# Attention setup: the constant rows of `k2` are written by GpSimd instead of VectorE, with a new handoff semaphore

A Trainium2 kernel in raw Bass, reviewed for correctness before it was run.

## The reference

~~~python
import numpy as np
import jax
import jax.numpy as jnp
def _softmax(x, axis=-1):
    return jax.nn.softmax(x, axis=axis)
def _gelu(x):
    return jax.nn.gelu(x, approximate=True)
def _silu(x):
    return jax.nn.silu(x)
def _sigmoid(x):
    return jax.nn.sigmoid(x)
def _layernorm(x, axis=-1, eps=1e-05):
    m = jnp.mean(x, axis=axis, keepdims=True)
    v = jnp.var(x, axis=axis, keepdims=True)
    return (x - m) / jnp.sqrt(v + eps)
def _scatter_add(tgt, idx, src, axis=0):
    return tgt.at[idx].add(src)
def _segment_sum(src, seg, n):
    return jax.ops.segment_sum(src, seg, n)
kernel_name = 'mk_gnn_ffn_d1_gnn_r8_986ba8'
def setup_inputs(seed: int=0):
    np.random.seed(seed)
    _w = jnp.asarray
    def _rec_inputs():
        import jax
        import jax.numpy as jnp
        _gk = jax.random.key(seed)
        x = -0.0001126 + 1 * jax.random.normal(jax.random.fold_in(_gk, 1), (1250, 768), jnp.float32)
        src = jax.random.randint(jax.random.fold_in(_gk, 2), (40000,), 0, 1250, jnp.int32)
        dst = jax.random.randint(jax.random.fold_in(_gk, 3), (40000,), 0, 1250, jnp.int32)
        _o = jnp.argsort(dst, stable=True)
        src = src[_o]
        dst = dst[_o]
        return (x, src, dst)
    x, src, dst = _rec_inputs()
    def _L0_gnn_setup():
        import jax, jax.numpy as jnp
        import numpy as np
        N_NODES = 1250
        N_EDGES = 20000
        NEG_SLOPE = 0.2
        def _gat_layer(x, src, dst, W, a_src, a_dst, bias, concat):
            N = x.shape[0]
            H, C = a_src.shape
            h = (x @ W).reshape(N, H, C)
            al_s = jnp.einsum('nhc,hc->nh', h, a_src)
            al_d = jnp.einsum('nhc,hc->nh', h, a_dst)
            e = jax.nn.leaky_relu(al_s[src] + al_d[dst], NEG_SLOPE)
            m = jax.ops.segment_max(e, dst, num_segments=N)
            ex = jnp.exp(e - m[dst])
            denom = jax.ops.segment_sum(ex, dst, num_segments=N)
            alpha = ex / (denom[dst] + 1e-16)
            msg = h[src] * alpha[:, :, None]
            out = jax.ops.segment_sum(msg, dst, num_segments=N)
            out = out.reshape(N, H * C) if concat else out.mean(axis=1)
            return out + bias
        key = jax.random.key(seed)
        ks = jax.random.split(key, 10)
        in_dim, hid, out_dim, heads = (768, 512, 768, 4)
        x = jax.random.normal(ks[0], (N_NODES, in_dim), dtype=jnp.float32)
        edge_index = jax.random.randint(ks[1], (2, N_EDGES), 0, N_NODES, dtype=jnp.int64)
        g = lambda k, shape, fan: jax.random.normal(k, shape, jnp.float32) / np.sqrt(fan)
        return {'x': x, 'edge_index': edge_index, 'W1': g(ks[2], (in_dim, heads * hid), in_dim), 'att_src1': g(ks[3], (heads, hid), hid), 'att_dst1': g(ks[4], (heads, hid), hid), 'b1': jnp.zeros((heads * hid,), jnp.float32), 'W2': g(ks[5], (heads * hid, out_dim), heads * hid), 'att_src2': g(ks[6], (1, out_dim), out_dim), 'att_dst2': g(ks[7], (1, out_dim), out_dim), 'b2': jnp.zeros((out_dim,), jnp.float32)}
    _L0_gnn_all = _L0_gnn_setup()
    _L0_gnn_in = {k: v for k, v in _L0_gnn_all.items() if k in ('W1', 'att_src1', 'att_dst1', 'b1', 'W2', 'att_src2', 'att_dst2', 'b2')}
    del _L0_gnn_all
    def _L0_ffn_setup():
        import jax, jax.numpy as jnp
        import numpy as np
        DIM = 768
        FF = 384
        E = 8
        K = 2
        H = 12
        HD = DIM // H
        LN_EPS = 1e-05
        def _layernorm(x, g, b):
            m = jnp.mean(x, axis=-1, keepdims=True)
            v = jnp.var(x, axis=-1, keepdims=True)
            return (x - m) * jax.lax.rsqrt(v + LN_EPS) * g + b
        def _attention(x, Wqkv, Wproj):
            B, T, D = x.shape
            qkv = (x @ Wqkv).reshape(B, T, 3, H, HD)
            q, k, v = (qkv[:, :, 0], qkv[:, :, 1], qkv[:, :, 2])
            scores = jnp.einsum('bqhd,bkhd->bhqk', q, k) * jnp.float32(HD) ** (-0.5)
            attn = jax.nn.softmax(scores, axis=-1)
            out = jnp.einsum('bhqk,bkhd->bqhd', attn, v).reshape(B, T, D)
            return out @ Wproj
        def _moe(x, Wrouter, W1, W2):
            B, T, D = x.shape
            xf = x.reshape(-1, D)
            N = xf.shape[0]
            logits = xf @ Wrouter
            topk_w, topk_idx = jax.lax.top_k(logits, K)
            topk_w = jax.nn.softmax(topk_w.astype(jnp.float32), axis=-1).astype(x.dtype)
            we = jnp.zeros((N, E), x.dtype).at[jnp.arange(N)[:, None], topk_idx].add(topk_w)
            def body(acc, expert):
                W1e, W2e, we_e = expert
                h = jax.nn.gelu(xf @ W1e, approximate=False)
                return (acc + we_e[:, None] * (h @ W2e), None)
            out, _ = jax.lax.scan(body, jnp.zeros_like(xf), (W1, W2, we.T))
            return out.reshape(B, T, D)
        key = jax.random.key(seed)
        ks = jax.random.split(key, 7)
        B, T = (4, 1024)
        init = lambda k, shape, fan: jax.random.normal(k, shape, jnp.float32) * fan ** (-0.5)
        return {'x': jax.random.normal(ks[0], (B, T, DIM), jnp.float32), 'Wqkv': init(ks[1], (DIM, 3 * DIM), DIM), 'Wproj': init(ks[2], (DIM, DIM), DIM), 'Wrouter': init(ks[3], (DIM, E), DIM), 'W1': init(ks[4], (E, DIM, FF), DIM), 'W2': init(ks[5], (E, FF, DIM), FF), 'ln1_g': jnp.ones((DIM,), jnp.float32), 'ln1_b': jnp.zeros((DIM,), jnp.float32), 'ln2_g': jnp.ones((DIM,), jnp.float32), 'ln2_b': jnp.zeros((DIM,), jnp.float32)}
    _L0_ffn_all = _L0_ffn_setup()
    _L0_ffn_in = {k: v for k, v in _L0_ffn_all.items() if k in ('Wqkv', 'Wproj', 'Wrouter', 'W1', 'W2', 'ln1_g', 'ln1_b', 'ln2_g', 'ln2_b')}
    del _L0_ffn_all
    return {'x': x, 'src': src, 'dst': dst, 'L0_gnn_W1': _L0_gnn_in['W1'], 'L0_gnn_att_src1': _L0_gnn_in['att_src1'], 'L0_gnn_att_dst1': _L0_gnn_in['att_dst1'], 'L0_gnn_b1': _L0_gnn_in['b1'], 'L0_gnn_W2': _L0_gnn_in['W2'], 'L0_gnn_att_src2': _L0_gnn_in['att_src2'], 'L0_gnn_att_dst2': _L0_gnn_in['att_dst2'], 'L0_gnn_b2': _L0_gnn_in['b2'], 'L0_ffn_Wqkv': _L0_ffn_in['Wqkv'], 'L0_ffn_Wproj': _L0_ffn_in['Wproj'], 'L0_ffn_Wrouter': _L0_ffn_in['Wrouter'], 'L0_ffn_W1': _L0_ffn_in['W1'], 'L0_ffn_W2': _L0_ffn_in['W2'], 'L0_ffn_ln1_g': _L0_ffn_in['ln1_g'], 'L0_ffn_ln1_b': _L0_ffn_in['ln1_b'], 'L0_ffn_ln2_g': _L0_ffn_in['ln2_g'], 'L0_ffn_ln2_b': _L0_ffn_in['ln2_b']}
def reference(x, src, dst, L0_gnn_W1, L0_gnn_att_src1, L0_gnn_att_dst1, L0_gnn_b1, L0_gnn_W2, L0_gnn_att_src2, L0_gnn_att_dst2, L0_gnn_b2, L0_ffn_Wqkv, L0_ffn_Wproj, L0_ffn_Wrouter, L0_ffn_W1, L0_ffn_W2, L0_ffn_ln1_g, L0_ffn_ln1_b, L0_ffn_ln2_g, L0_ffn_ln2_b):
    import jax
    import jax.numpy as jnp
    def _L0_gnn_ref(x, edge_index, W1, att_src1, att_dst1, b1, W2, att_src2, att_dst2, b2):
        import jax, jax.numpy as jnp
        import numpy as np
        N_NODES = 1250
        N_EDGES = 20000
        NEG_SLOPE = 0.2
        def _gat_layer(x, src, dst, W, a_src, a_dst, bias, concat):
            N = x.shape[0]
            H, C = a_src.shape
            h = (x @ W).reshape(N, H, C)
            al_s = jnp.einsum('nhc,hc->nh', h, a_src)
            al_d = jnp.einsum('nhc,hc->nh', h, a_dst)
            e = jax.nn.leaky_relu(al_s[src] + al_d[dst], NEG_SLOPE)
            m = jax.ops.segment_max(e, dst, num_segments=N)
            ex = jnp.exp(e - m[dst])
            denom = jax.ops.segment_sum(ex, dst, num_segments=N)
            alpha = ex / (denom[dst] + 1e-16)
            msg = h[src] * alpha[:, :, None]
            out = jax.ops.segment_sum(msg, dst, num_segments=N)
            out = out.reshape(N, H * C) if concat else out.mean(axis=1)
            return out + bias
        N = x.shape[0]
        loops = jnp.arange(N, dtype=edge_index.dtype)
        src = jnp.concatenate([edge_index[0], loops])
        dst = jnp.concatenate([edge_index[1], loops])
        h = jax.nn.elu(_gat_layer(x, src, dst, W1, att_src1, att_dst1, b1, concat=True))
        out = _gat_layer(h, src, dst, W2, att_src2, att_dst2, b2, concat=False)
        return out
    def _L0_ffn_ref(x, Wqkv, Wproj, Wrouter, W1, W2, ln1_g, ln1_b, ln2_g, ln2_b):
        import jax, jax.numpy as jnp
        import numpy as np
        DIM = 768
        FF = 384
        E = 8
        K = 2
        H = 12
        HD = DIM // H
        LN_EPS = 1e-05
        def _layernorm(x, g, b):
            m = jnp.mean(x, axis=-1, keepdims=True)
            v = jnp.var(x, axis=-1, keepdims=True)
            return (x - m) * jax.lax.rsqrt(v + LN_EPS) * g + b
        def _attention(x, Wqkv, Wproj):
            B, T, D = x.shape
            qkv = (x @ Wqkv).reshape(B, T, 3, H, HD)
            q, k, v = (qkv[:, :, 0], qkv[:, :, 1], qkv[:, :, 2])
            scores = jnp.einsum('bqhd,bkhd->bhqk', q, k) * jnp.float32(HD) ** (-0.5)
            attn = jax.nn.softmax(scores, axis=-1)
            out = jnp.einsum('bhqk,bkhd->bqhd', attn, v).reshape(B, T, D)
            return out @ Wproj
        def _moe(x, Wrouter, W1, W2):
            B, T, D = x.shape
            xf = x.reshape(-1, D)
            N = xf.shape[0]
            logits = xf @ Wrouter
            topk_w, topk_idx = jax.lax.top_k(logits, K)
            topk_w = jax.nn.softmax(topk_w.astype(jnp.float32), axis=-1).astype(x.dtype)
            we = jnp.zeros((N, E), x.dtype).at[jnp.arange(N)[:, None], topk_idx].add(topk_w)
            def body(acc, expert):
                W1e, W2e, we_e = expert
                h = jax.nn.gelu(xf @ W1e, approximate=False)
                return (acc + we_e[:, None] * (h @ W2e), None)
            out, _ = jax.lax.scan(body, jnp.zeros_like(xf), (W1, W2, we.T))
            return out.reshape(B, T, D)
        x = x + _attention(_layernorm(x, ln1_g, ln1_b), Wqkv, Wproj)
        x = x + _moe(_layernorm(x, ln2_g, ln2_b), Wrouter, W1, W2)
        return x
    edge_index = jnp.stack([src, dst])
    x = x + _L0_gnn_ref(_layernorm(x, axis=-1), edge_index, L0_gnn_W1, L0_gnn_att_src1, L0_gnn_att_dst1, L0_gnn_b1, L0_gnn_W2, L0_gnn_att_src2, L0_gnn_att_dst2, L0_gnn_b2)
    x = x + _L0_ffn_ref(_layernorm(x, axis=-1)[None], L0_ffn_Wqkv, L0_ffn_Wproj, L0_ffn_Wrouter, L0_ffn_W1, L0_ffn_W2, L0_ffn_ln1_g, L0_ffn_ln1_b, L0_ffn_ln2_g, L0_ffn_ln2_b)[0]
    return x
_drawn_inputs = setup_inputs
def setup_inputs(seed=0):
    import zlib
    import numpy as np
    out = dict(_drawn_inputs(seed))
    spreads = {'L0_gnn_b1': (0.0, 0.1),
     'L0_gnn_b2': (0.0, 0.1),
     'L0_ffn_ln1_g': (1.0, 0.2),
     'L0_ffn_ln1_b': (0.0, 0.1),
     'L0_ffn_ln2_g': (1.0, 0.2),
     'L0_ffn_ln2_b': (0.0, 0.1)}
    factors = {'L0_gnn_att_dst1': 3.044, 'L0_gnn_att_src2': 2.742, 'L0_gnn_att_dst2': 7.268}
    for name, (base, spread) in spreads.items():
        noise = np.random.default_rng([zlib.crc32(name.encode()), seed]).standard_normal(out[name].shape)
        drawn = base * np.exp(spread * noise) if base else spread * noise
        out[name] = jnp.asarray(drawn.astype(out[name].dtype))
    for name, factor in factors.items():
        out[name] = (out[name] * factor).astype(out[name].dtype)
    return out
~~~

## The kernel before

This version passed the check below.

Parts that the change does not touch are left out, as marked.

~~~python
from contextlib import ExitStack
import numpy as np
import concourse.bass as bass
from concourse import mybir
DT = mybir.dt
F32, F16, BF16, I32, U16 = DT.float32, DT.float16, DT.bfloat16, DT.int32, DT.uint16
ALU = mybir.AluOpType
ACT = mybir.ActivationFunctionType
AX = mybir.AxisListType
P = 128
N = 1250
NT = -(-N // P)
NPAD = NT * P
LAST = N - (NT - 1) * P
D = 768
DC = D // P
HID, HEADS = 512, 4
HC = HID * HEADS // P
EDGES = 40000
FF, EXPERTS = 384, 8
FC = FF // P
TOP = 2
SLOT_TILES = (TOP * N + EXPERTS * (P - 1)) // P
ATT_HEADS, HD = 12, 64
PAIRS = ATT_HEADS // 2
EPS = 1e-5
SLOPE = 0.2
WSCALE = 64.0
NO_EDGE = -1e30
WIDE = 2 * -(-N // 6)
BLOCKS = [(0, WIDE), (WIDE, (N - WIDE) // 2), (WIDE + (N - WIDE) // 2, N - WIDE - (N - WIDE) // 2)]
DHALF = D // 2
# ... lines 33 to 36 left out
def sbuf(nc, scope, name, shape, dtype):
    return scope.enter_context(nc.sbuf_tensor(name, shape, dtype))
def semaphore(nc, scope, name):
    sem = scope.enter_context(nc.semaphore(name))
# ... lines 41 to 57 left out
def constants(nc, s):
    with ExitStack() as scope:
        zeroed = semaphore(nc, scope, "c_zeroed")
        ident_done = semaphore(nc, scope, "c_ident_done")
        block = scope.enter_context(nc.Block())
        @block.gpsimd
        def _(pool):
            pool.memset(s.ident[:, :], 0.0).then_inc(zeroed, 1)
            pool.wait_ge(zeroed, 1)
            pool.affine_select(out=s.ident[:, :], in_=s.ident[:, :], compare_op=ALU.not_equal, fill=1.0,
                               base=0, pattern=[[-1, P]], channel_multiplier=1).then_inc(ident_done, 1)
# ... lines 69 to 75 left out
def norm_transpose(nc, s, tag, x, out_norm, xt, twice=False, gain=None, bias=None, loaded=None,
# ... lines 77 to 79 left out
    with ExitStack() as scope:
        sb = lambda name, shape, dtype: sbuf(nc, scope, f"{tag}_{name}", shape, dtype)
        sem = lambda name: semaphore(nc, scope, f"{tag}_{name}")
# ... lines 83 to 214 left out
TILE_E = 125
GROUP = 10
TILES_E = EDGES // TILE_E
GROUPS_E = TILES_E // GROUP
WIN = 48
KEYS = NT * WIN
CT_COLS = NPAD + WIN
def count_edges(nc, s, x, x_loaded):
    POOL_TILES = (1, 3, 4, 6, 8, 9)
    chunks = [(0, P), (P, P), (2 * P, TILES_E - 2 * P)]
    with ExitStack() as scope:
        sb = lambda name, shape, dtype: sbuf(nc, scope, f"e_{name}", shape, dtype)
        sem = lambda name: semaphore(nc, scope, f"e_{name}")
# ... lines 228 to 300 left out
        def _(dve):
# ... lines 302 to 385 left out
            STEPS = 7
            ones_column = s.ones[:, 0:1]
            E_ = TILE_E
# ... lines 389 to 490 left out
def project_nodes(nc, s, tag, xt, weights, w32, w_loaded, att_src, att_dst, heads, h_hi, h_lo, attention, load_xt=None):
# ... lines 492 to 494 left out
    with ExitStack() as scope:
        sb = lambda name, shape, dtype: sbuf(nc, scope, f"{tag}_{name}", shape, dtype)
        sem = lambda name: semaphore(nc, scope, f"{tag}_{name}")
# ... lines 498 to 575 left out
def edge_maxima(nc, s, tag, heads, attention, source02, offsets, offsets_b=None):
    with ExitStack() as scope:
        sb = lambda name, shape, dtype: sbuf(nc, scope, f"{tag}_{name}", shape, dtype)
        sem = lambda name: semaphore(nc, scope, f"{tag}_{name}")
# ... lines 580 to 723 left out
class EdgeWeights:
    KP = NT // 2
    SLOTS = 4
    def __init__(self, nc, s, scope, tag, units, width, attention, source02, offsets, off_places, in_psum,
# ... lines 728 to 735 left out
        self.offsets_spread = semaphore(nc, scope, f"{tag}_offsets_spread")
        self.upper_ready = semaphore(nc, scope, f"{tag}_upper_ready")
        self.score_ready = semaphore(nc, scope, f"{tag}_score_ready")
        self.exp_ready = semaphore(nc, scope, f"{tag}_exp_ready")
        self.weight_ready = semaphore(nc, scope, f"{tag}_weight_ready")
        self.hi_ready = semaphore(nc, scope, f"{tag}_hi_ready")
        self.lo_ready = semaphore(nc, scope, f"{tag}_lo_ready")
# ... lines 743 to 790 left out
def aggregate_heads(nc, s, attention, source02, offsets, h_hi, h_lo, bias, scratch_hi, scratch_lo, ahead):
    units = [(j, block) for j in range(HEADS) for block in BLOCKS]
    HCC = HID // P
    chunks = len(units) * HCC
    with ExitStack() as scope:
        sb = lambda name, shape, dtype: sbuf(nc, scope, f"g1_{name}", shape, dtype)
        sem = lambda name: semaphore(nc, scope, f"g1_{name}")
        def off_places(u):
            return [s.ps[2 * (u % 2) + i][:, 0:units[u][1][1]] for i in range(2)]
        DEN, AGG = s.ps[4], (s.ps[5], s.ps[6], s.ps[7])
# ... lines 801 to 941 left out
def project_hidden(nc, s, weights, w32, w_loaded, att_src, att_dst, scratch_hi, scratch_lo, h_hi, h_lo, attention):
    with ExitStack() as scope:
        sb = lambda name, shape, dtype: sbuf(nc, scope, f"p2_{name}", shape, dtype)
        sem = lambda name: semaphore(nc, scope, f"p2_{name}")
# ... lines 946 to 960 left out
        EARLY_BANKS = 4
# ... lines 962 to 1043 left out
def aggregate_nodes(nc, s, attention, source02, offsets_b, h_hi, h_lo, x_dram, bias, x1, x1_stats, x1_dram):
    units = [(0, (at, min(256, N - at))) for at in range(0, N, 256)]
    with ExitStack() as scope:
        sb = lambda name, shape, dtype: sbuf(nc, scope, f"g2_{name}", shape, dtype)
        sem = lambda name: semaphore(nc, scope, f"g2_{name}")
# ... lines 1049 to 1059 left out
        added = sem("added")
        kept = sem("kept")
        block = scope.enter_context(nc.Block())
        @block.sync
        def _(sp):
            sp.dma_start(b2[:, :], bias.rearrange("(a d) -> a d", a=1).to_broadcast([P, D])).then_inc(loaded, 16)
            sp.wait_ge(pads_zeroed, 1)
            load_nodes(sp, x1, x_dram, loaded)
            for t in range(NT):
                sp.wait_ge(added, 2 * (t + 1))
                sp.dma_start(x1_dram[t * P:t * P + rows(t), :], x1[0:rows(t), t, :]).then_inc(kept, 16)
            sp.wait_ge(kept, 16 * NT)
        @block.scalar
        def _(act):
            for n in range(weights.steps + 2):
                if n < weights.steps:
                    weights.act_upper(act, n)
                if 0 <= n - 1 < weights.steps:
                    weights.act_exp(act, n - 1)
                if 0 <= n - 2:
                    weights.act_hi(act, n - 2, summed, 2)
        @block.vector
        def _(dve):
            def finish(t):
                r = rows(t)
                lead, tail = s.ps[2 + 2 * (t % 3)], s.ps[3 + 2 * (t % 3)]
                dve.wait_ge(summed, t + 1)
                dve.reciprocal(inverse[0:r, t:t + 1], tail[0:r, DHALF:DHALF + 1]).then_inc(inverse_ready, 1)
                dve.wait_ge(inverse_ready, t + 1)
                for half, bank in ((0, lead), (1, tail)):
                    cols = slice(half * DHALF, (half + 1) * DHALF)
                    dve.scalar_tensor_tensor(out=x1[0:r, t, cols], in0=bank[0:r, 0:DHALF],
                                             scalar=inverse[0:r, t:t + 1], in1=x1[0:r, t, cols], op0=ALU.mult,
                                             op1=ALU.add).then_inc(added, 1)
                for half in range(2):
                    dve.wait_ge(added, 2 * t + half + 1)
                    dve.bn_stats(x1_stats[:, t, half, :], x1[:, t, half * DHALF:(half + 1) * DHALF])
            dve.memset(x1[96:P, NT - 1, :], 0.0).then_inc(pads_zeroed, 1)
            for n in range(weights.steps + 1):
                if n < weights.steps:
                    weights.dve_score(dve, n)
                if n >= 1:
                    weights.dve_weight(dve, n - 1)
                if n == EdgeWeights.KP:
                    dve.wait_ge(loaded, 48)
                    for t in range(NT):
                        dve.tensor_tensor(x1[0:rows(t), t, :], x1[0:rows(t), t, :], b2[0:rows(t), :], ALU.add
                                          ).then_inc(based, 1)
                    dve.wait_ge(based, NT)
                u, q = divmod(n, EdgeWeights.KP)
                if 2 <= u < len(units) and q == 1:
                    finish(2 * u - 3)
                if 1 <= u < len(units) and q == 3:
                    finish(2 * u - 2)
            for t in range(NT - 3, NT):
                finish(t)
        @block.gpsimd
        def _(pool):
            for n in range(weights.steps):
                weights.pool_lo(pool, n)
        @block.tensor
        def _(pe):
            for t in range(NT):
                u, at = t // 2, (t % 2) * P
                r = rows(t)
                if t % 2 == 0:
                    pe.wait_ge(weights.lo_ready, EdgeWeights.KP * (u + 1))
                if t >= 3:
                    pe.wait_ge(added, 2 * (t - 2))
                lead, tail = s.ps[2 + 2 * (t % 3)], s.ps[3 + 2 * (t % 3)]
                for half, bank in ((0, lead), (1, tail)):
                    cols = slice(half * DHALF, (half + 1) * DHALF + half)
                    out = bank[0:r, 0:DHALF + half]
                    for k in range(NT):
                        ins = pair_product(pe, out, weights.hi[:, u % 2, k, at:at + r],
                                           weights.lo[:, u % 2, k, at:at + r], h_hi[:, k, cols], h_lo[:, k, cols],
                                           k == 0, k == NT - 1)
                ins.then_inc(summed, 1)
def load_qkv(eng, w32, w_qkv, i, m, sem):
    eng.dma_start(w32[:, (3 * i + m) % 2, :, :], w_qkv[:, m * D + i * P:m * D + (i + 1) * P]
                  .rearrange("(k p) n -> p k n", p=P)).then_inc(sem, 16)
def attend(nc, s, xt, w_qkv, w32, w_loaded, out_hi, out_lo):
    SLOTS = len(BLOCKS) * NT
    WIDTH = [512, 512, NPAD - 1024]
    scale = float(HD) ** -0.5
    todo = [[("qk", m, g)] for m in range(2) for g in range(3)]
    QK_JOBS = len(todo)
    maxima_jobs = [("max", hd, t, g) for hd in range(2) for t in range(NT) for g in range(3)]
    MAX_SLOTS = SLOTS - QK_JOBS - 4
    V_TILES = 2
    V_AT = (1, 3, 5, 7, 9)
    for n in range(MAX_SLOTS):
        count = -(-len(maxima_jobs) // (MAX_SLOTS - n))
        todo.append([maxima_jobs.pop(0) for _ in range(count)])
        if n in V_AT:
            todo[-1].insert(0, ("v", 2, V_AT.index(n)))
    todo += [[], [("row", 0)], [("row", 1), ("row", 2)], []]
    jobs = [job for slot_jobs in todo for job in slot_jobs]
    JOBS = len(jobs)
    plan = [[jobs.index(job) for job in slot_jobs] for slot_jobs in todo]
    LAST_MAX = max(n for n, job in enumerate(jobs) if job[0] == "max")
    LAST_V = max(n for n, job in enumerate(jobs) if job[0] == "v")
    act_jobs = [n for n, job in enumerate(jobs) if job[0] != "max"]
    SPLIT_SLOTS = {9: 0, 13: 1, 19: 2}
    RING = 4
    with ExitStack() as scope:
        sb = lambda name, shape, dtype: sbuf(nc, scope, f"a_{name}", shape, dtype)
        sem = lambda name: semaphore(nc, scope, f"a_{name}")
        w_hi = sb("w_hi", [P, 3, DC, P], F16)
        w_lo = sb("w_lo", [P, 3, DC, P], F16)
        q1, q2, k1, k2 = (sb(name, [P, 2, 2, NPAD], F16) for name in ("q1", "q2", "k1", "k2"))
        v_hi = sb("v_hi", [P, 2, NT, P], F16)
        v_lo = sb("v_lo", [P, 2, NT, P], F16)
        maxima = sb("maxima", [P, 2 * NT, 3], F32)
        greatest = sb("greatest", [P, 2, NT], F32)
        stack = sb("stack", [P, NT, P], F16)
        work = sb("work", [P, RING, 2, 512], F32)
        p_hi = sb("p_hi", [P, RING, 2, 512], F16)
        p_lo = sb("p_lo", [P, RING, 2, 512], F16)
        inverse = sb("inverse", [P, 512], F32)
        value = sb("value", [P, 2, 512], F32)
        zeroed = sem("zeroed")
        stacks_zeroed = sem("stacks_zeroed")
        w_hi_ready = sem("w_hi_ready")
        w_lo_ready = sem("w_lo_ready")
        job_product = sem("job_product")
        job_act = sem("job_act")
        job_dve = sem("job_dve")
        maxima_ready = sem("maxima_ready")
        scores_ready = sem("scores_ready")
        exp_ready = sem("exp_ready")
        hi_ready = sem("hi_ready")
        lo_ready = [sem(f"lo_ready{i}") for i in range(2)]
        pv_done = sem("pv_done")
        den_copied = sem("den_copied")
        acc_copied = sem("acc_copied")
        inverse_ready = sem("inverse_ready")
        value_ready = sem("value_ready")
        out_hi_ready = sem("out_hi_ready")
        out_lo_ready = sem("out_lo_ready")
        ACC, DEN = s.ps[4], s.ps[5]
        blocks_done = PAIRS * len(BLOCKS)
        block = scope.enter_context(nc.Block())
        def slot(n):
            i, r = divmod(n, SLOTS)
            b, k = divmod(r, NT)
            return i, b, k, BLOCKS[b][0], BLOCKS[b][1], rows(k)
        def pools(n):
            i, r = divmod(n, SLOTS)
            if i == PAIRS - 1:
                return n % 2 == 1
            return r % 4 != 0 if QK_JOBS <= r < QK_JOBS + MAX_SLOTS else r % 3 == 2
        def job_bank(i, n):
            return s.ps[6 + (i * JOBS + n) % 2]
        def act_count(i, n):
            return i * len(act_jobs) + sum(m <= n for m in act_jobs)
        def wait_lo(eng, n):
            eng.wait_ge(lo_ready[pools(n)], sum(pools(m) == pools(n) for m in range(n + 1)))
        def split_weights(eng, n):
            i, b, k, at, w, r = slot(n)
            eng.wait_ge(hi_ready, n + 1)
            eng.tensor_tensor(p_lo[0:r, n % RING, :, 0:w], work[0:r, n % RING, :, 0:w], p_hi[0:r, n % RING, :, 0:w],
                              ALU.subtract).then_inc(lo_ready[pools(n)], 1)
        def copy_den(act, nb):
            w = BLOCKS[nb % len(BLOCKS)][1]
            act.wait_ge(pv_done, NT * (nb + 1))
            if nb >= 1:
                act.wait_ge(value_ready, nb)
            act.activation(inverse[:, 0:w], DEN[:, 0:w], ACT.Copy).then_inc(den_copied, 1)
        def copy_acc(dve, nb):
            w = BLOCKS[nb % len(BLOCKS)][1]
            dve.wait_ge(pv_done, NT * (nb + 1))
            if nb >= 2:
                dve.wait_ge(out_lo_ready, nb - 1)
            dve.tensor_copy(value[:, nb % 2, 0:w], ACC[:, 0:w]).then_inc(acc_copied, 1)
        def finish_hi(act, nb):
            i, b = divmod(nb, len(BLOCKS))
            at, w = BLOCKS[b]
            act.wait_ge(value_ready, nb + 1)
            act.activation(out_hi[:, i, at:at + w], value[:, nb % 2, 0:w], ACT.Copy).then_inc(out_hi_ready, 1)
        def finish_value(dve, nb):
            w = BLOCKS[nb % len(BLOCKS)][1]
            dve.wait_ge(den_copied, nb + 1)
            dve.reciprocal(inverse[:, 0:w], inverse[:, 0:w]).then_inc(inverse_ready, 1)
            dve.wait_ge(inverse_ready, nb + 1)
            dve.wait_ge(acc_copied, nb + 1)
            dve.tensor_tensor(value[:, nb % 2, 0:w], value[:, nb % 2, 0:w], inverse[:, 0:w], ALU.mult
                              ).then_inc(value_ready, 1)
        def finish_lo(dve, nb):
            i, b = divmod(nb, len(BLOCKS))
            at, w = BLOCKS[b]
            dve.wait_ge(out_hi_ready, nb + 1)
            dve.tensor_tensor(out_lo[:, i, at:at + w], value[:, nb % 2, 0:w], out_hi[:, i, at:at + w], ALU.subtract
                              ).then_inc(out_lo_ready, 1)
        @block.sync
        def _(sp):
            for n in range(3 * PAIRS):
                i, m = divmod(n, 3)
                if n < 2:
                    continue
                sp.wait_ge(w_lo_ready, n - 1)
                load_qkv(sp, w32, w_qkv, i, m, w_loaded[n % 2])
        @block.gpsimd
        def _(pool):
            pool.memset(stack[:, :, :], 0.0).then_inc(zeroed, 1)
            pool.memset(maxima[:, :, :], 0.0).then_inc(zeroed, 1)
            for n in range(PAIRS * SLOTS):
                if pools(n):
                    split_weights(pool, n)
        @block.scalar
        def _(act):
            def split(i, m):
                n = 3 * i + m
                act.wait_ge(w_loaded[n % 2], 16 * (n // 2 + 1))
                if i >= 1:
                    act.wait_ge(job_product, (i - 1) * JOBS + (QK_JOBS if m < 2 else LAST_V + 1))
                act.activation(w_hi[:, m, :, :], w32[:, n % 2, :, :], ACT.Copy, scale=WSCALE).then_inc(w_hi_ready, 1)
            def job(i, n):
                kind, *what = jobs[n]
                if kind == "max":
                    return
                bank = job_bank(i, n)
                act.wait_ge(job_product, i * JOBS + n + 1)
                if kind == "qk":
                    m, g = what
                    first = (q1, k1)[m]
                    w = WIDTH[g]
                    act.activation(first[0:64, i % 2, 0, g * 512:g * 512 + w], bank[0:64, 0:w], ACT.Copy,
                                   scale=1 / WSCALE)
                    ins = act.activation(first[64:P, i % 2, 1, g * 512:g * 512 + w], bank[64:P, 0:w], ACT.Copy,
                                         scale=1 / WSCALE)
                elif kind == "v":
                    g = what[1]
                    tiles = slice(V_TILES * g, V_TILES * (g + 1))
                    ins = act.activation(v_hi[:, i % 2, tiles, :].rearrange("p t n -> p (t n)"), bank[:, 0:V_TILES * P],
                                         ACT.Copy, scale=1 / WSCALE)
                else:
                    g, = what
                    ins = act.activation(q2[64:97, i % 2, 0, g * 512:g * 512 + WIDTH[g]], bank[64:97, 0:WIDTH[g]],
                                         ACT.Copy)
                ins.then_inc(job_act, 1)
            for m in range(3):
                split(0, m)
            act.wait_ge(stacks_zeroed, 2)
            for n in range(JOBS):
                job(0, n)
            for m in range(3):
                split(1, m)
            for n in range(PAIRS * SLOTS):
                i, b, k, at, w, r = slot(n)
                act.wait_ge(scores_ready, n + 1)
                if n >= RING:
                    wait_lo(act, n - RING)
                for hd in range(2):
                    ins = act.activation(work[0:r, n % RING, hd, 0:w], s.ps[2 * (n % 2) + hd][0:r, 0:w], ACT.Exp,
                                         scale=scale)
                ins.then_inc(exp_ready, 1)
                if k == 2 and n > NT:
                    copy_den(act, n // NT - 1)
                act.wait_ge(exp_ready, n + 1)
                if n >= RING:
                    act.wait_ge(pv_done, n - RING + 1)
                act.activation(p_hi[0:r, n % RING, :, 0:w], work[0:r, n % RING, :, 0:w], ACT.Copy).then_inc(hi_ready, 1)
                if k == 5 and n > NT:
                    finish_hi(act, n // NT - 1)
                if i + 1 < PAIRS:
                    for j in plan[n % SLOTS]:
                        job(i + 1, j)
                    if n % SLOTS in SPLIT_SLOTS and i + 2 < PAIRS:
                        split(i + 2, SPLIT_SLOTS[n % SLOTS])
            copy_den(act, blocks_done - 1)
            finish_hi(act, blocks_done - 1)
        @block.vector
        def _(dve):
            def split(i, m):
                n = 3 * i + m
                dve.wait_ge(w_hi_ready, n + 1)
                dve.scalar_tensor_tensor(out=w_lo[:, m, :, :], in0=w32[:, n % 2, :, :], scalar=WSCALE,
                                         in1=w_hi[:, m, :, :], op0=ALU.mult, op1=ALU.subtract).then_inc(w_lo_ready, 1)
            def job(i, n):
                kind, *what = jobs[n]
                bank = job_bank(i, n)
                if kind == "qk":
                    m, g = what
                    w = WIDTH[g]
                    cols = slice(g * 512, g * 512 + w)
                    first = (q1, k1)[m]
                    dve.wait_ge(job_act, act_count(i, n))
                    for hd, (a, b) in enumerate(((0, 64), (64, 0))):
                        hi = first[a:a + 64, i % 2, hd, cols]
                        lo = q2[a:a + 64, i % 2, hd, cols] if m == 0 else k1[b:b + 64, i % 2, hd, cols]
                        again = q1[b:b + 64, i % 2, hd, cols] if m == 0 else k2[a:a + 64, i % 2, hd, cols]
                        dve.scalar_tensor_tensor(out=lo, in0=bank[a:a + 64, 0:w], scalar=1 / WSCALE, in1=hi,
                                                 op0=ALU.mult, op1=ALU.subtract)
                        ins = dve.tensor_copy(again, hi)
                elif kind == "v":
                    g = what[1]
                    tiles = slice(V_TILES * g, V_TILES * (g + 1))
                    dve.wait_ge(job_act, act_count(i, n))
                    ins = dve.scalar_tensor_tensor(
                        out=v_lo[:, i % 2, tiles, :].rearrange("p t n -> p (t n)"), in0=bank[:, 0:V_TILES * P],
                        scalar=1 / WSCALE, in1=v_hi[:, i % 2, tiles, :].rearrange("p t n -> p (t n)"),
                        op0=ALU.mult, op1=ALU.subtract)
                elif kind == "max":
                    hd, t, g = what
                    dve.wait_ge(job_product, i * JOBS + n + 1)
                    ins = dve.tensor_reduce(maxima[0:rows(t), hd * NT + t, g:g + 1], bank[0:rows(t), 0:BLOCKS[g][1]],
                                            AX.X, ALU.max)
                else:
                    g, = what
                    dve.wait_ge(job_act, act_count(i, n))
                    ins = dve.tensor_copy(q2[0:33, i % 2, 1, g * 512:g * 512 + WIDTH[g]], bank[0:33, 0:WIDTH[g]])
                ins.then_inc(job_dve, 1)
                if n == LAST_MAX:
                    dve.wait_ge(job_dve, i * JOBS + n + 1)
                    dve.tensor_reduce(greatest[:, :, :].rearrange("p h t -> p (h t)"), maxima[:, :, :], AX.X, ALU.max
                                      ).then_inc(maxima_ready, 1)
                    dve.wait_ge(maxima_ready, 5 * i + 1)
                    for hd, b in ((0, 64), (1, 0)):
                        dve.tensor_scalar(stack[:, :, b], greatest[:, hd, :], -1.0, None, ALU.mult
                                          ).then_inc(maxima_ready, 1)
                    dve.wait_ge(maxima_ready, 5 * i + 3)
                    for hd, b in ((0, 64), (1, 0)):
                        dve.scalar_tensor_tensor(out=stack[:, :, b + 32], in0=greatest[:, hd, :], scalar=-1.0,
                                                 in1=stack[:, :, b], op0=ALU.mult, op1=ALU.subtract
                                                 ).then_inc(maxima_ready, 1)
            split(0, 0)
            dve.memset(q2[:, :, :, :], 0.0).then_inc(stacks_zeroed, 1)
            split(0, 1)
            dve.memset(k2[:, :, :, :], 0.0).then_inc(stacks_zeroed, 1)
            split(0, 2)
            dve.wait_ge(stacks_zeroed, 2)
            for hd, b in ((0, 64), (1, 0)):
                dve.memset(k2[b:b + 1, :, hd, :], 1.0)
                dve.memset(k2[b + 32:b + 33, :, hd, :], 1.0)
            dve.wait_ge(zeroed, 2)
            for n in range(JOBS):
                job(0, n)
            for m in range(3):
                split(1, m)
            for n in range(PAIRS * SLOTS):
                i, b, k, at, w, r = slot(n)
                if k == 2 and n > NT:
                    copy_acc(dve, n // NT - 1)
                if not pools(n):
                    split_weights(dve, n)
                if k == 3 and n > NT:
                    finish_value(dve, n // NT - 1)
                if k == 7 and n > NT:
                    finish_lo(dve, n // NT - 1)
                if i + 1 < PAIRS:
                    for j in plan[n % SLOTS]:
                        job(i + 1, j)
                    if n % SLOTS in SPLIT_SLOTS and i + 2 < PAIRS:
                        split(i + 2, SPLIT_SLOTS[n % SLOTS])
            copy_acc(dve, blocks_done - 1)
            finish_value(dve, blocks_done - 1)
            finish_lo(dve, blocks_done - 1)
        @block.tensor
        def _(pe):
            xt_hi, xt_lo = xt
            def job(i, n):
                kind, *what = jobs[n]
                bank = job_bank(i, n)
                if i * JOBS + n >= 2:
                    pe.wait_ge(job_dve, i * JOBS + n - 1)
                if kind == "qk":
                    m, g = what
                    w = WIDTH[g]
                    if g == 0:
                        pe.wait_ge(w_lo_ready, 3 * i + m + 1)
                    for k in range(DC):
                        cols = slice(g * 512, g * 512 + w)
                        ins = pair_product(pe, bank[:, 0:w], w_hi[:, m, k, :], w_lo[:, m, k, :], xt_hi[:, k, cols],
                                           xt_lo[:, k, cols], k == 0, k == DC - 1)
                elif kind == "v":
                    g = what[1]
                    if g == 0:
                        pe.wait_ge(w_lo_ready, 3 * i + 3)
                    for t in range(V_TILES * g, V_TILES * (g + 1)):
                        for k in range(DC):
                            nodes = slice(t * P, (t + 1) * P)
                            ins = pair_product(pe, bank[:, (t % V_TILES) * P:(t % V_TILES + 1) * P], xt_hi[:, k, nodes],
                                               xt_lo[:, k, nodes], w_hi[:, 2, k, :], w_lo[:, 2, k, :], k == 0,
                                               k == DC - 1)
                elif kind == "max":
                    hd, t, g = what
                    at, w = BLOCKS[g]
                    if n == QK_JOBS:
                        pe.wait_ge(job_dve, i * JOBS + QK_JOBS)
                    ins = pe.matmul(bank[0:rows(t), 0:w], q1[:, i % 2, hd, t * P:t * P + rows(t)],
                                    k1[:, i % 2, hd, at:at + w], start=True, stop=True)
                else:
                    g, = what
                    pe.wait_ge(maxima_ready, 5 * i + 5)
                    for t in range(4 * g, min(4 * g + 4, NT)):
                        ins = pe.matmul(bank[:, (t % 4) * P:(t % 4 + 1) * P], stack[:, t, :], s.ident16[:, :],
                                        start=True, stop=True)
                ins.then_inc(job_product, 1)
            def scores(n):
                i, b, k, at, w, r = slot(n)
                if n % SLOTS == 0:
                    pe.wait_ge(job_dve, (i + 1) * JOBS)
                if n >= 2:
                    pe.wait_ge(exp_ready, n - 1)
                for hd in range(2):
                    out = s.ps[2 * (n % 2) + hd][0:r, 0:w]
                    keys = slice(k * P, k * P + r)
                    pe.matmul(out, k1[:, i % 2, hd, keys], q1[:, i % 2, hd, at:at + w], start=True, stop=False)
                    ins = pe.matmul(out, k2[:, i % 2, hd, keys], q2[:, i % 2, hd, at:at + w], start=False, stop=True)
                ins.then_inc(scores_ready, 1)
            def values(n):
                i, b, k, at, w, r = slot(n)
                wait_lo(pe, n)
                if k == 0 and n >= NT:
                    pe.wait_ge(acc_copied, n // NT)
                    pe.wait_ge(den_copied, n // NT)
                for v, p, first, last in ((v_hi, p_hi, True, False), (v_hi, p_lo, False, False), (v_lo, p_hi, False, True)):
                    for hd in range(2):
                        dims = slice(hd * HD, (hd + 1) * HD)
                        pe.matmul(ACC[dims, 0:w], v[0:r, i % 2, k, dims], p[0:r, n % RING, hd, 0:w],
                                  start=(first and k == 0), stop=(last and k == NT - 1))
                for p, first in ((p_hi, True), (p_lo, False)):
                    for hd in range(2):
                        dims = slice(hd * HD, (hd + 1) * HD)
                        ins = pe.matmul(DEN[dims, 0:w], s.ones16[0:r, 0:HD], p[0:r, n % RING, hd, 0:w],
                                        start=(first and k == 0), stop=(not first and k == NT - 1))
                ins.then_inc(pv_done, 1)
            for n in range(JOBS):
                job(0, n)
            scores(0)
            for n in range(PAIRS * SLOTS):
                i = n // SLOTS
                if n + 1 < PAIRS * SLOTS:
                    scores(n + 1)
                todo_now = plan[n % SLOTS] if i + 1 < PAIRS else []
                for j in todo_now[0:2]:
                    job(i + 1, j)
                if n >= 2:
                    values(n - 2)
                for j in todo_now[2:]:
                    job(i + 1, j)
            values(PAIRS * SLOTS - 2)
            values(PAIRS * SLOTS - 1)
def project_out(nc, s, xt, w_proj, x2, x2_stats):
    with ExitStack() as scope:
        w32 = sbuf(nc, scope, "o_w32", [P, DC, D], F32)
        w_hi = sbuf(nc, scope, "o_w_hi", [P, DC, D], F16)
        w_lo = sbuf(nc, scope, "o_w_lo", [P, DC, D], F16)
        w_loaded = [semaphore(nc, scope, f"o_w_loaded{i}") for i in range(DC)]
        w_hi_ready = semaphore(nc, scope, "o_w_hi_ready")
        w_lo_ready = semaphore(nc, scope, "o_w_lo_ready")
        summed = semaphore(nc, scope, "o_summed")
        added = semaphore(nc, scope, "o_added")
        block = scope.enter_context(nc.Block())
        @block.sync
        def _(sp):
            for k in range(DC):
                sp.dma_start(w32[:, k, :], w_proj[k * P:(k + 1) * P, :]).then_inc(w_loaded[k], 16)
# ... lines 1519 to 1561 left out
PIECES = DC // 2 + FC
W_SLOTS = 3
EARLY = 2
PER_TILE = 3
class ExpertWeights:
    AT_NORM = (range(0, 6), range(6, 9))
    def __init__(self, nc, scope, w1, w2):
# ... lines 1569 to 1571 left out
        self.loaded = [semaphore(nc, scope, f"x_loaded{i}") for i in range(W_SLOTS)]
        self.scaled = semaphore(nc, scope, "x_scaled")
        self.hi_ready = semaphore(nc, scope, "x_hi_ready")
        self.lo_ready = semaphore(nc, scope, "x_lo_ready")
# ... lines 1576 to 1611 left out
def route(nc, s, xt, w_router, row_pair, weights, slot_of, gate_of, expert_of):
    with ExitStack() as scope:
        sb = lambda name, shape, dtype: sbuf(nc, scope, f"r_{name}", shape, dtype)
        sem = lambda name: semaphore(nc, scope, f"r_{name}")
# ... lines 1616 to 1783 left out
def experts(nc, s, weights, slot_of, gate_of, expert_of, result, x1_dram, slot_out, out):
    with ExitStack() as scope:
        sb = lambda name, shape, dtype: sbuf(nc, scope, f"x_{name}", shape, dtype)
        sem = lambda name: semaphore(nc, scope, f"x_{name}")
# ... lines 1788 to 1815 left out
        LAST_SPLIT = max(i for i in range(SLOT_TILES) if len(pieces_of(i)) > 0)
        X1_FROM = 2
        ROW_HI, ROW_LO, UP, HID, DOWN = s.ps[0], s.ps[1], s.ps[2], s.ps[4], (s.ps[5], s.ps[6])
# ... lines 1819 to 2001 left out
def ffn(nc, s, a, out):
    slot_out = nc.dram_tensor("slot_out", (SLOT_TILES * P, D), F32, kind="Internal").ap()
    with ExitStack() as scope:
        xt = [sbuf(nc, scope, f"fxt_{i}", [P, DC, NPAD], F16) for i in ("hi", "lo")]
        heads_t = [sbuf(nc, scope, f"heads_{i}", [P, DC, NPAD], F16) for i in ("hi", "lo")]
        with ExitStack() as attention:
            qkv_w32 = sbuf(nc, attention, "qkv_w32", [P, 2, DC, P], F32)
            qkv_loaded = [semaphore(nc, attention, f"qkv_loaded{i}") for i in range(2)]
# ... lines 2010 to 2030 left out
def setup(nc, s, scope):
    s.ps = [scope.enter_context(nc.psum_tensor(f"bank{i}", [P, 512], F32)) for i in range(8)]
# ... lines 2033 to 2040 left out
def gnn(nc, s, a):
    hidden_hi = nc.dram_tensor("hidden_hi", (HC, P, N), F16, kind="Internal").ap()
    hidden_lo = nc.dram_tensor("hidden_lo", (HC, P, N), F16, kind="Internal").ap()
    with ExitStack() as scope:
# ... lines 2045 to 2049 left out
        x_loaded = semaphore(nc, scope, "x_loaded")
        count_edges(nc, s, a["x"], x_loaded)
        w2_32 = sbuf(nc, scope, "w2_32", [P, W2_SLOTS, D], F32)
        w2_loaded = [semaphore(nc, scope, f"w2_loaded{i}") for i in range(W2_SLOTS)]
# ... lines 2054 to 2056 left out
        with ExitStack() as layer:
            h_hi = sbuf(nc, layer, "h_hi", [P, NT, HEADS * HID], F16)
            h_lo = sbuf(nc, layer, "h_lo", [P, NT, HEADS * HID], F16)
            with ExitStack() as inner:
                xt = [sbuf(nc, inner, f"xt_{i}", [P, DC, NPAD], F16) for i in ("hi", "lo")]
                w1_32 = sbuf(nc, inner, "w1_32", [P, DC, HID], F32)
                w1_loaded = semaphore(nc, inner, "w1_loaded")
# ... lines 2064 to 2078 left out
def program(nc, a, out):
    with ExitStack() as scope:
# ... lines 2081 to 2084 left out
        s.x1_dram = nc.dram_tensor("x1_kept", (N, D), F32, kind="Internal").ap()
        s.slot_rows = nc.dram_tensor("slot_rows", (SLOT_TILES * P, 2 * D), F16, kind="Internal").ap()
# ... lines 2087 to 2089 left out
_INS = ["x", "src", "dst"] + ["L0_gnn_" + n for n in ("W1", "att_src1", "att_dst1", "b1", "W2", "att_src2",
        "att_dst2", "b2")] + ["L0_ffn_" + n for n in ("Wqkv", "Wproj", "Wrouter", "W1", "W2", "ln1_g", "ln1_b",
        "ln2_g", "ln2_b")]
def kernel(**inputs):
# ... lines 2094 to 2097 left out
    for name in _INS:
        arrays[f"in_{name}"] = np.ascontiguousarray(inputs[name])
        args[name] = nc.dram_tensor(f"in_{name}", arrays[f"in_{name}"].shape, DT.from_np(arrays[f"in_{name}"].dtype),
                                    kind="ExternalInput").ap()
    out = nc.dram_tensor("out_0", (N, D), F32, kind="ExternalOutput").ap()
# ... lines 2103 to 2106 left out
~~~

## The change

The score product carries the negated row maximum as extra contraction rows, so `k2` needs rows of ones at partitions 64 and 96 for head 0 and at partitions 0 and 32 for head 1. The change takes these four single-partition memsets off VectorE, which is busy splitting weights at the start of attention, and gives them to GpSimd, which is idle there. GpSimd waits until its own clears and VectorE's zeroing of `q2` and `k2` have finished, writes the ones and raises `constants_ready`. VectorE then needs one wait where it had two.

~~~diff
--- before.py
+++ after.py
@@ -1179,8 +1179,9 @@
         inverse = sb("inverse", [P, 512], F32)
         value = sb("value", [P, 2, 512], F32)
         zeroed = sem("zeroed")
         stacks_zeroed = sem("stacks_zeroed")
+        constants_ready = sem("constants_ready")
         w_hi_ready = sem("w_hi_ready")
         w_lo_ready = sem("w_lo_ready")
         job_product = sem("job_product")
         job_act = sem("job_act")
@@ -1262,8 +1263,14 @@
         @block.gpsimd
         def _(pool):
             pool.memset(stack[:, :, :], 0.0).then_inc(zeroed, 1)
             pool.memset(maxima[:, :, :], 0.0).then_inc(zeroed, 1)
+            pool.wait_ge(zeroed, 2)
+            pool.wait_ge(stacks_zeroed, 2)
+            for hd, b in ((0, 64), (1, 0)):
+                pool.memset(k2[b:b + 1, :, hd, :], 1.0)
+                ins = pool.memset(k2[b + 32:b + 33, :, hd, :], 1.0)
+            ins.then_inc(constants_ready, 1)
             for n in range(PAIRS * SLOTS):
                 if pools(n):
                     split_weights(pool, n)
         @block.scalar
@@ -1387,13 +1394,9 @@
             dve.memset(q2[:, :, :, :], 0.0).then_inc(stacks_zeroed, 1)
             split(0, 1)
             dve.memset(k2[:, :, :, :], 0.0).then_inc(stacks_zeroed, 1)
             split(0, 2)
-            dve.wait_ge(stacks_zeroed, 2)
-            for hd, b in ((0, 64), (1, 0)):
-                dve.memset(k2[b:b + 1, :, hd, :], 1.0)
-                dve.memset(k2[b + 32:b + 33, :, hd, :], 1.0)
-            dve.wait_ge(zeroed, 2)
+            dve.wait_ge(constants_ready, 1)
             for n in range(JOBS):
                 job(0, n)
             for m in range(3):
                 split(1, m)
~~~

## The check

The check is the build for the chip, then a run in the instruction-level simulator with its race detector on. The run must end, and the outputs must be finite and agree with the reference within bounds. The ways it can end:

A. it passes
B. a data race: two accesses to the same memory (SBUF, PSUM or DRAM) that nothing orders, a PSUM bank conflict among them
C. a semaphore race: a wait that different increments can meet, or an increment or clear that is not ordered with a wait and can change what the wait sees
D. deadlock or hang: instructions wait on each other for ever, whether the build finds the cycle, the simulator stops, or the run times out
E. NaN or inf turns up in an output or on the way
F. wrong values: finite, but they differ from the reference by more than the check allows
G. a read of memory that was never written or still holds another tile's data, or an access out of bounds
H. the build refuses the kernel: no space, an operand or instruction that the hardware rules do not allow, or a check of the builder such as low-precision accumulation
I. the chip stops the program with an error

## The review, before the run

**Zero fill before the ones.** VectorE zeroes all of `k2`, and the ones must land afterwards. The two VectorE memsets each add 1 to `stacks_zeroed`, and nothing else increments it. `pool.wait_ge(stacks_zeroed, 2)` therefore passes only after both fills have completed. The new waits do not change what ScalarE's own wait for 2 sees.

**Ones against later VectorE writes of `k2`.** The `qk` job with `m == 1` writes `k2[a:a + 64, i % 2, hd, cols]`. That is partitions 0–63 for head 0 and 64–127 for head 1. The ones lie at 64 and 96 for head 0 and at 0 and 32 for head 1, so the regions are disjoint and no later trip overwrites the constants. VectorE also waits for `constants_ready` before its first job.

**Ones against TensorE reads.** `scores(0)` starts with `pe.wait_ge(job_dve, (i + 1) * JOBS)`. Those increments come from VectorE after its `constants_ready` wait, so the chain is GpSimd, VectorE, TensorE. The old kernel already relied on such a chain: GpSimd's clear of `stack` reached TensorE through `zeroed`, VectorE and `maxima_ready`.

**Removed waits.** VectorE no longer waits on `zeroed` or on `stacks_zeroed`.
- `maxima` and `stack` are cleared by GpSimd, which now waits `zeroed >= 2` itself before the memset that raises `constants_ready`.
- VectorE's rewrite of its own zeroed `q2` and `k2` is ordered through GpSimd's wait on `stacks_zeroed`.
- ScalarE still waits on `stacks_zeroed` before its jobs, which include the `row` write into `q2`.

**One increment for four memsets.** This is the place that deserves the least trust. The memsets run in the order partition 64, 96, 0, 32, and only the last carries `constants_ready`. By the Trainium skill's "GPSIMD Engine Reference", each Q7 core serves 16 partitions, so these rows belong to cores 4, 6, 0 and 2. That page warns that consecutive Pool instructions are no barrier between cores.

The warning concerns a following Pool instruction that reads another core's output, and no memset here reads anything. The same page says that an instruction completes only when all eight cores have finished, idle ones included. The TensorE page calls GpSimd strict FIFO per Q7. Each core therefore answers for the last memset only after its own share of the earlier ones, and the last completion covers all four. A detector that credited the increment only to the core with active lanes would report a race on `k2`. That is the main remaining risk.

**Deadlock.** GpSimd now waits on VectorE. VectorE reaches the second zero fill after `split(0, 0)` and `split(0, 1)`, which need `w_hi_ready` of 1 and 2 from ScalarE. ScalarE needs only the weight loads for those. The third load waits for `w_lo_ready >= 1`, which `split(0, 0)` gives. VectorE waits for `constants_ready` after `split(0, 2)`, with no GpSimd input needed earlier. GpSimd's `split_weights` loop comes after the ones and feeds nothing before them. There is no cycle.

**Counts.** `constants_ready` has one increment and one wait for 1, outside every loop. `zeroed` reaches 2 once. One more semaphore is small against the 256 on the core, of which some are reserved.

**Legality and values.** Start partitions 0, 32, 64 and 96 with one partition each are ordinary, and the target is SBUF. The access pattern, the F16 dtype and the value 1.0 are the same as before. Both `i % 2` buffers are filled through the full second dimension. Padding columns are covered, since the last dimension is whole. PSUM banks, the job plan and the arithmetic are untouched.

Chances: A 0.80, B 0.12, C 0.02, D 0.02, E 0.01, F 0.01, G 0.01, H 0.01, I 0.00.

Forecast: A

## The result

The version passed the check.

## Which parts matter

Each of these was run through the same check:

- the change without its part at lines 1266 to 1266 (from `for n in range(PAIRS * SLOTS):`) of the kernel before: deadlocked ("DeadlockException: Deadlock detected! / simulate(): machine quiescent with 64 timeline(s) still parked — deadlock: /   core 0 I-12235: parked on SemWait { wait: SyncWait { sync_type: semaphore, id: 234, ant_name: Some("a_w_lo_ready"), wait_mode: sem_ge_imm, wait_value: Some(4), wait_reg: None }, receive_overhead_ns: 0 }")
- the change without its part at lines 1391 to 1395 (from `dve.wait_ge(stacks_zeroed, 2)`) of the kernel before: failed with a data race ("RaceCondition: Single-core race (core 0) / WRITE(a_k2) without proper synchronization with prior op WRITE(a_k2) which is DVE instruction #1638, but this WRITE is only synchronized with DVE instructions through #1636. / Prior Instruction I-14100 : DVE Memset wait:S[a_stacks_zeroed]>=2 out=[dt.float16@a_k2_set+327680:[[5120, 1], [2560, 2], [1, 1280]]] mode=Const constant=15360 ")

## Why

The version passed the build and the simulator run with the race detector on. Two runs with parts left out show that the GpSimd half and the VectorE half must move together.

**GpSimd's ones after VectorE's zero fill.** VectorE clears all of `k2` with `dve.memset(k2[:, :, :, :], 0.0).then_inc(stacks_zeroed, 1)`. GpSimd holds its ones behind `pool.wait_ge(stacks_zeroed, 2)`. Exactly two increments feed that semaphore, one from the `q2` fill and one from the `k2` fill, so 2 means both are done. A wait for 1 could have passed on the `q2` fill alone; that was not run.

**One writer of each constant row.** With VectorE's old lines kept in place of its `constants_ready` wait, the run failed with a race between two writes of `a_k2`. The printed access starts at element 327680 with 5120 elements per partition (2 × 2 × 1280), which is partition 64. Its constant 15360 is 1.0 in fp16.

So VectorE's own ones memset collided with GpSimd's at the first place written. The message says the later write is synchronised with DVE only through #1636, while the unordered write is #1638. That fits GpSimd being ordered after the zero fill by `stacks_zeroed` and after nothing later; the instruction numbers themselves are not mapped to lines. Storing the same value twice does not excuse an unordered overlap.

**The handoff.** VectorE's `dve.wait_ge(constants_ready, 1)` stands after `split(0, 2)` and before its jobs. Without GpSimd's inserted lines nothing raises that semaphore, and the run deadlocked.

The printed parked wait is `a_w_lo_ready` at 4. In code order, `sp.wait_ge(w_lo_ready, n - 1)` reaches 4 at `n` = 5. The splits before VectorE's wait, `split(0, 0)` to `split(0, 2)`, raise `w_lo_ready` to 3. The fourth increment is in `split(1, 0)`, after `dve.wait_ge(constants_ready, 1)` and after the job loop. By the code the sync engine therefore waits for VectorE, and VectorE waits for a semaphore nobody raises. The excerpt prints only the first of these waits.

In the full version there is no cycle. GpSimd needs only its own clears and VectorE's two fills, and both fills come before VectorE's wait.

**TensorE's reads of `k2`.** `scores` waits `job_dve >= (i + 1) * JOBS`. VectorE issues those increments after its `constants_ready` wait, so the ones reach TensorE through VectorE. VectorE's later writes of `k2` cover partitions 0–63 for head 0 and 64–127 for head 1. The ones sit at 64 and 96 for head 0 and at 0 and 32 for head 1, so they survive.

**Dropped waits.** VectorE no longer waits on `zeroed`. GpSimd takes it over with `pool.wait_ge(zeroed, 2)` ahead of the memsets, so `constants_ready` also covers the clears of `stack` and `maxima`.

**Not settled.** The single increment on the last of four memsets was accepted, but no run puts it elsewhere. Removing only VectorE's `constants_ready` wait, or only GpSimd's wait on `zeroed`, was not run either.

## On a chip

The increment hangs on the last of the four memsets alone. The Trainium skill's "GPSIMD Engine Reference" says an instruction completes only when all eight cores have signalled, and its tensor-engine page calls GpSimd strict FIFO per Q7, so the single increment should cover all four there too. No chip run is shown.

## The review in hindsight

The forecast was right. The deciding step was to follow `constants_ready` through VectorE to TensorE by way of `job_dve`, together with the check that `stacks_zeroed` has exactly two increments.

The review named the single increment for four memsets as the least trusted place. It answered that doubt with per-core order and the all-cores completion rule rather than by appeal to the old kernel, and it left the detector's view as the main remaining risk. The detector accepted it.

The two runs with parts left out agree with the review's ordering. GpSimd's ones are ordered after VectorE's work by `stacks_zeroed` and no further. VectorE's progress past its new wait rests on the new increment. No step of the review is contradicted by what was run.

## What to carry to other kernels

When initialisation moves from one engine to another, remove the old writes together with adding the new ones. The run that kept both, without VectorE's new wait, failed as a write–write race although both stored 1.0. Check that the new writer waits for the last earlier write of the same bytes, and that the old engine's replacement wait has an increment somewhere: without one, the run deadlocked and the printed parked wait was on a different semaphore. When an engine drops a wait, find the engine that now makes it, and confirm that its signal comes afterwards and that the first engine waits for that signal before it touches the bytes.
